# A change to a kernel

A Trainium2 kernel in raw Bass. Each change is traced through the code before it is run; then its result is given, and at the end why.

## The inputs

From the reference program:

~~~python
kernel_name = 'mk_adaln_d1_jaxref_r4_58890e'
_drawn_inputs = setup_inputs
def setup_inputs(seed: int=0):
    np.random.seed(seed)
    _w = jnp.asarray
    def _L0_attn_setup():
        import jax, jax.numpy as jnp
        import numpy as np
        B, T, EMB, HEADS = (4, 512, 256, 16)
        CHUNK = EMB // HEADS
        key = jax.random.key(seed)
        kx, kq, kk, kv, ku = jax.random.split(key, 5)
        s = CHUNK ** (-0.5)
        return {'x': jax.random.normal(kx, (B, T, EMB), jnp.float32), 'Wq': jax.random.normal(kq, (CHUNK, CHUNK), jnp.float32) * s, 'Wk': jax.random.normal(kk, (CHUNK, CHUNK), jnp.float32) * s, 'Wv': jax.random.normal(kv, (CHUNK, CHUNK), jnp.float32) * s, 'Wu': jax.random.normal(ku, (EMB, EMB), jnp.float32) * EMB ** (-0.5), 'bu': jnp.zeros((EMB,), jnp.float32)}
    _L0_attn_in = _L0_attn_setup()
    def _L0_ffn_setup():
        import jax, jax.numpy as jnp
        import numpy as np
        E = 16
        K = 4
        NG = 4
        TG = 2
        SCALE = 2.5
        NORM_TOPK = True
        H = 256
        I = 128
        SH_I = I * 2
        B, S = (2, 512)
        key = jax.random.key(seed)
        ks = jax.random.split(key, 9)
        def w(k, shape, fan_in):
            return jax.random.normal(k, shape, jnp.float32) * (1.0 / np.sqrt(fan_in))
        return {'hidden_states': jax.random.normal(ks[0], (B, S, H), jnp.float32), 'gate_w': w(ks[1], (E, H), H), 'gate_bias': jnp.zeros((E,), jnp.float32), 'Wg': w(ks[2], (E, I, H), H), 'Wu': w(ks[3], (E, I, H), H), 'Wd': w(ks[4], (E, H, I), I), 'Ws_g': w(ks[5], (SH_I, H), H), 'Ws_u': w(ks[6], (SH_I, H), H), 'Ws_d': w(ks[7], (H, SH_I), SH_I)}
    _L0_ffn_in = _L0_ffn_setup()
    _L0_c = _w((lambda *s: np.random.randn(*s).astype(np.float32) * 0.05)(1, 256))
    _L0_wmod = _w((lambda *s: np.random.randn(*s).astype(np.float32) * 0.05)(256, 6 * 256) * 256 ** (-0.5))
    _d = {'L0_attn_x': _L0_attn_in['x'], 'L0_attn_Wq': _L0_attn_in['Wq'], 'L0_attn_Wk': _L0_attn_in['Wk'], 'L0_attn_Wv': _L0_attn_in['Wv'], 'L0_attn_Wu': _L0_attn_in['Wu'], 'L0_attn_bu': _L0_attn_in['bu'], 'L0_ffn_gate_w': _L0_ffn_in['gate_w'], 'L0_ffn_gate_bias': _L0_ffn_in['gate_bias'], 'L0_ffn_Wg': _L0_ffn_in['Wg'], 'L0_ffn_Wu': _L0_ffn_in['Wu'], 'L0_ffn_Wd': _L0_ffn_in['Wd'], 'L0_ffn_Ws_g': _L0_ffn_in['Ws_g'], 'L0_ffn_Ws_u': _L0_ffn_in['Ws_u'], 'L0_ffn_Ws_d': _L0_ffn_in['Ws_d'], 'L0_c': _L0_c, 'L0_wmod': _L0_wmod}
    _x0 = _d['L0_attn_x']
    _d['L0_attn_x'] = jax.random.normal(jax.random.fold_in(jax.random.key(seed), 1), (1, 4096, 256), dtype=_x0.dtype)
    del _x0
    return _d
def setup_inputs(seed=0):
    import zlib
    import numpy as np
    out = dict(_drawn_inputs(seed))
    spreads = {'L0_attn_bu': (0.0, 0.1), 'L0_ffn_gate_bias': (0.0, 0.1)}
    factors = {}
    for name, (base, spread) in spreads.items():
        noise = np.random.default_rng([zlib.crc32(name.encode()), seed]).standard_normal(out[name].shape)
        drawn = base * np.exp(spread * noise) if base else spread * noise
        out[name] = jnp.asarray(drawn.astype(out[name].dtype))
    for name, factor in factors.items():
        out[name] = (out[name] * factor).astype(out[name].dtype)
    return out
~~~

## The kernel

This version passes the check below. Parts that the changes do not touch are left out, as marked.

~~~python
import itertools
from contextlib import ExitStack
import concourse.bass as bass
from concourse import mybir
F32 = mybir.dt.float32
F32R = mybir.dt.float32r
BF16 = mybir.dt.bfloat16
I32 = mybir.dt.int32
ALU = mybir.AluOpType
ACT = mybir.ActivationFunctionType
AX_X = mybir.AxisListType.X
P = 128
T = 4096
D = 256
H = 16
C = D // H
NS = D // P
NT = T // P
BW = 512
NB = T // BW
TPB = BW // P
# ... lines 22 to 25 left out
HG = H // NG4
# ... lines 27 to 32 left out
NG = 4
TG = 2
RSCALE = 2.5
I = 128
U = E + 2
WU = 2 * NS * I + D
EPG = E // NG
XW = D + E + NG
NTILES = (T * TG + NG * (BW - 1)) // BW
# ... lines 42 to 49 left out
        for part in range(3):
            load_k_part(eng, t, d, G, ab, part, c0, c1, which)
def load_k_part(eng, t, d, G, ab, part, c0, c1, which):
    rows = d["ks"][part % 2, HG * C * G:HG * C * (G + 1), c0:c1]
    r0 = RG * ab + C * part
    eng.dma_start(t["K"][G % 2][r0:r0 + C, :, c0:c1].bitcast(F32),
                  rows.rearrange("(p g c) n -> g c p n", g=2, c=C)[ab]).then_inc(which, 16)
def load_q(eng, t, d, n):
    G, j = BLOCKS[n]
    for ab in range(2):
        for part in range(3):
            rows = d["qs"][part // 2, HG * C * G:HG * C * (G + 1), j * BW:(j + 1) * BW]
            r0 = RG * ab + C * part
            eng.dma_start(t["Q"][r0:r0 + C, n % QR, :, :].bitcast(F32),
                          rows.rearrange("(p g c) n -> g c p n", g=2, c=C)[ab]).then_inc(t["s_q"][n % QR], 16)
def stored(eng, t, c):
    eng.wait_ge(t["s_store"][c % 4], 16 * (c // 4 + 1))
def prepare(nc, t, d):
    with ExitStack() as ctx:
        def sb(name, shape, dt):
            return ctx.enter_context(nc.sbuf_tensor(name, shape, dt))
        def sem(name):
            return ctx.enter_context(nc.semaphore(name))
# ... lines 73 to 90 left out
        half = sb("half", [P, NT], F32)
# ... lines 92 to 96 left out
        tp = [ctx.enter_context(nc.psum_tensor(f"tp{i}", [P, BW], F32)) for i in range(2)]
# ... lines 98 to 109 left out
        s_tp, s_hT, s_wbd = sem("transposed"), sem("hT_ready"), sem("wbd_ready")
# ... lines 111 to 114 left out
        with nc.Block() as block:
# ... lines 116 to 142 left out
            def _(pool):
# ... lines 144 to 157 left out
                pool.memset(half[:, :], -0.5).then_inc(s_const, 1)
                pool.wait_ge(s_const, 1)
                def power(g):
                    pool.wait_ge(s_ve, g + 1)
                    c0, c1 = g * GT, (g + 1) * GT
                    pool.tensor_tensor(rstd[:, c0:c1], ve[:, c0:c1], half[:, c0:c1], ALU.pow).then_inc(s_rstd, 1)
# ... lines 164 to 182 left out
            def _(dve):
# ... lines 184 to 197 left out
                def modulation():
                    dve.wait_ge(s_modp, 1)
                    link(dve.tensor_copy(t["mod"][:, 0:4], modp[:, 0:4]))
                    dve.tensor_scalar(t["mod"][:, 2:4], t["mod"][:, 2:4], 1.0, None, ALU.add).then_inc(s_mod, 1)
# ... lines 202 to 219 left out
                def statistics(g):
# ... lines 221 to 228 left out
                    dve.tensor_scalar(ve[:, ts[0]:ts[-1] + 1], mv[:, ts[0]:ts[-1] + 1, 1], EPS, None,
                                      ALU.add).then_inc(s_ve, 1)
                def normalised(b):
                    dve.wait_ge(s_rstd, b // 2 + 1)
                    if b >= 2:
                        dve.wait_ge(s_tp, NS * (b - 1))
# ... lines 235 to 263 left out
            def _(act):
# ... lines 265 to 272 left out
                def modulated(b):
                    for s in range(NS):
                        act.wait_ge(s_tp, NS * b + s + 1)
# ... lines 276 to 286 left out
                for c, (b, s, w) in enumerate(chunks):
# ... lines 288 to 292 left out
                    act.activation(hl[:, c % PR, 0, :], qk[c % QKR][:, :], ACT.Copy).then_inc(s_hi, 1)
# ... lines 294 to 296 left out
            def _(pe):
# ... lines 298 to 306 left out
                def turn(b):
                    pe.wait_ge(s_xn, TPB * (b + 1))
                    for s in range(NS):
# ... lines 310 to 314 left out
                        ins.then_inc(s_tp, 1)
# ... lines 316 to 360 left out
S_RING = 2
# ... lines 362 to 384 left out
def attention_order():
    jobs = []
# ... lines 387 to 399 left out
    ring, sent, asked, weighed = [0], [0], [0], [0]
# ... lines 401 to 407 left out
    def scores(now, most=len(jobs)):
        until = sent[0] + most
        while sent[0] < min(until, len(jobs)) and target(now) >= sent[0] + 1 - 1e-6:
            x, first, last = jobs[sent[0]]
# ... lines 412 to 421 left out
    def closing(now):
        before = len(events)
# ... lines 424 to 490 left out
def attend(nc, t, d):
    with ExitStack() as ctx:
        def sb(name, shape, dt):
            return ctx.enter_context(nc.sbuf_tensor(name, shape, dt))
        def sem(name):
            return ctx.enter_context(nc.semaphore("at_" + name))
# ... lines 497 to 508 left out
        S = [ctx.enter_context(nc.psum_tensor(f"S{i}", [P, 2, BW], F32)) for i in range(S_RING)]
# ... lines 510 to 524 left out
        for kind, e in events:
# ... lines 526 to 532 left out
            def need(name, which, value):
                if value > reached.get(name, 0):
                    reached[name] = value
                    eng.wait_ge(which, value)
# ... lines 537 to 539 left out
        with nc.Block() as block:
# ... lines 541 to 625 left out
            def _(pe):
# ... lines 627 to 634 left out
                for kind, e in events:
# ... lines 636 to 685 left out
                    elif kind == "PV":
# ... lines 687 to 696 left out
                        for a in range(HG):
                            ins = pe.matmul(O[32 * a:32 * a + VC, c0:c1], V[:, G, k, VC * a:VC * (a + 1)],
                                            prob[:, s % NP, a, c0:c1], start=s in FIRST and h == 0,
                                            stop=s in LAST, tile_position=(0, 32 * a),
                                            skip_group_check=True)
                        ins.then_inc(s_pv, 1)
                    elif kind == "MT":
# ... lines 704 to 706 left out
                        pe.transpose(S[slot % S_RING][0:HG * TPB, 0, 0:P], nm[:, n % 2, :],
                                     t["identf"][:, :]).then_inc(s_full, 1)
# ... lines 709 to 717 left out
            def _(act):
                need = needs(act)
                for kind, e in events:
# ... lines 721 to 731 left out
                    elif kind == "X":
# ... lines 733 to 735 left out
                        act.activation(wraw[:, :], ST[i % ST_BANKS][:, 0:D], ACT.Copy).then_inc(s_wl, 16)
                    elif kind == "OD":
# ... lines 738 to 740 left out
                        act.activation(od[:, e % 2, :], O[:, :], ACT.Copy).then_inc(s_od, 1)
# ... lines 742 to 781 left out
def project(nc, t, d, whole):
    with ExitStack() as ctx:
        def sb(name, shape, dt):
            return ctx.enter_context(nc.sbuf_tensor(name, shape, dt))
        def sem(name):
            return whole.enter_context(nc.semaphore(name))
# ... lines 788 to 796 left out
        half = sb("half2", [P, TPB], F32)
# ... lines 798 to 814 left out
        xe = t["xe"]
# ... lines 816 to 832 left out
        def scalar(act):
# ... lines 834 to 836 left out
            def turned(b):
                if b >= 1:
                    act.wait_ge(s_pj, 2 * b)
                for s in range(NS):
                    act.wait_ge(s_tpy, NS * b + s + 1)
                    act.activation(yT[:, s, :], tpy[s][:, :], ACT.Copy).then_inc(s_yT, 1)
# ... lines 843 to 852 left out
            def normed(b):
                for s in range(NS):
                    act.wait_ge(s_tpx, NS * b + s + 1)
                    act.activation(h2[:, b % 2, s, :], tpx[s][:, :], ACT.Copy).then_inc(s_h2, 1)
# ... lines 857 to 870 left out
        def gpsimd(pool):
# ... lines 872 to 879 left out
            pool.memset(half[:, :], -0.5).then_inc(s_half, 1)
# ... lines 881 to 884 left out
            link(pool.tensor_copy(r["earlier"], r["every"]))
# ... lines 886 to 901 left out
            def biased(b):
                pool.wait_ge(s_xg[b], 16)
                pool.tensor_tensor(x_of(b), x_of(b), t["gab"][:, D:2 * D].unsqueeze(1).broadcast_to([P, TPB, D]),
                                   ALU.add).then_inc(s_xb, 1)
# ... lines 906 to 913 left out
        def vector(dve):
# ... lines 915 to 933 left out
            def residual(b):
                dve.wait_ge(s_xb, b + 1)
                for i in range(2):
                    dve.wait_ge(s_pj, 2 * b + i + 1)
                    x = x_of(b)[:, 2 * i:2 * i + 2, :]
                    dve.tensor_tensor(x, x, pj[i][:, :].rearrange("p (a n) -> p a n", a=2),
                                      ALU.add).then_inc(s_x1r, 1)
# ... lines 941 to 950 left out
                dve.tensor_scalar(ve[:, b % 2, :], mv[:, b % 2, :, 1], EPS, None, ALU.add).then_inc(s_ve, 1)
            def modulated(b):
                rows = xe[:, TPB * b:TPB * b + TPB, 0:D]
# ... lines 954 to 960 left out
                dve.tensor_tensor(rows, rows, t["modB"][:, 0, :].unsqueeze(1).broadcast_to([P, TPB, D]),
                                  ALU.add).then_inc(s_xn, 1)
# ... lines 963 to 976 left out
            route(6 * NT)
            dve.nop().then_inc(s_rows, 1)
        def tensor(pe):
            def turn(b):
                for s in range(NS):
                    if b >= 1:
                        pe.wait_ge(s_yT, NS * (b - 1) + s + 1)
                    for i in range(TPB):
                        ins = pe.transpose(tpy[s][:, i * P:(i + 1) * P],
                                           t["y"][:, TPB * b + i, s * P:(s + 1) * P], t["identf"][:, :])
# ... lines 987 to 998 left out
            def normed(b):
                pe.wait_ge(s_xn, b + 1)
                for s in range(NS):
                    if b >= 1:
                        pe.wait_ge(s_h2, NS * (b - 1) + s + 1)
                    for i in range(TPB):
                        ins = pe.transpose(tpx[s][:, i * P:(i + 1) * P],
                                           xe[:, TPB * b + i, s * P:(s + 1) * P], t["identf"][:, :])
# ... lines 1007 to 1034 left out
QT = 4 * TPB
def routing_space(buf):
    sizes = (("sc0", QT * E), ("sc1", QT * E), ("sfc", QT * E), ("left", QT * E), ("earlier", P), ("every", P),
             ("first_row", QT * NG), ("chosen0", QT * NG), ("chosen1", QT * NG), ("gs", QT * NG), ("grank", QT * NG),
             ("gtmp", QT * NG), ("place", QT * NG), ("top", QT * 8), ("wsum", QT), ("both", QT), ("later", QT),
             ("carry", 3 * NG), ("bias", E), ("steps8", NB), ("upto4", NG * NG), ("tile_no", NTILES),
             ("tile_16", NTILES), ("ntile", NG), ("cum", NG), ("skip", NTILES), ("row_f", NTILES))
# ... lines 1042 to 1053 left out
    r["past"] = flat[:, 0:NTILES * NG].rearrange("p (t e) -> p t e", e=NG)
    r["over"] = flat[:, NTILES * NG:NTILES * NG + NG * NB].rearrange("p (e n) -> p e n", n=NB)
    r["all_g"] = flat[:, NTILES * NG + NG * NB:NTILES * NG + NG * NB + NTILES]
    return r
def choose(dve, t, g, s_mask):
# ... lines 1059 to 1062 left out
        ins = dve.memset(grank[:, :, i:i + 1], float(NG - 1 - i))
    yield ins
    yield dve.tensor_tensor(sfc, score, r["bias"].unsqueeze(1).broadcast_to([P, QT, E]), ALU.add)
# ... lines 1066 to 1075 left out
    yield dve.tensor_tensor(gs, gs, gtmp, ALU.add)
    for k in range(1, NG):
        m = NG - k
        yield dve.tensor_tensor(gtmp[:, :, 0:m], gs[:, :, 0:m], gs[:, :, k:NG], ALU.is_ge)
        yield dve.tensor_tensor(grank[:, :, k:NG], grank[:, :, k:NG], gtmp[:, :, 0:m], ALU.add)
        yield dve.tensor_tensor(grank[:, :, 0:m], grank[:, :, 0:m], gtmp[:, :, 0:m], ALU.subtract)
    dve.tensor_scalar(mask, grank, float(TG) - 0.5, None, ALU.is_lt).then_inc(s_mask, 1)
    dve.wait_ge(s_mask, 1)
    yield dve.tensor_tensor(g4, g4, mask.unsqueeze(3).broadcast_to([P, QT, NG, E // NG]), ALU.mult)
    yield dve.tensor_scalar(gtmp, mask, -1.0, -MASKED, ALU.add, ALU.mult)
    yield dve.tensor_tensor(g4, g4, gtmp.unsqueeze(3).broadcast_to([P, QT, NG, E // NG]), ALU.add)
    for i in range(QT):
        ins = dve.max(top[:, i, :], sfc[:, i, :])
# ... lines 1089 to 1091 left out
        ins = dve.match_replace(left[:, i, :], top[:, i, :], sfc[:, i, :], MASKED)
# ... lines 1093 to 1095 left out
    yield dve.tensor_reduce(wsum, score, AX_X, ALU.add)
    yield dve.tensor_scalar(wsum, wsum, 1e-20, None, ALU.add)
    yield dve.reciprocal(wsum, wsum)
    yield dve.tensor_scalar(wsum, wsum, RSCALE, None, ALU.mult)
    xe = t["xe"][:, g * QT:(g + 1) * QT, :]
    dve.tensor_tensor(xe[:, :, D:D + E], score, wsum.unsqueeze(2).broadcast_to([P, QT, E]), ALU.mult)
    slots = xe[:, :, D + E:XW]
    yield dve.tensor_copy(slots[:, :, 0], t["token2"][:, g * QT:(g + 1) * QT])
    for k in range(1, NG):
        yield dve.tensor_tensor(slots[:, :, k], slots[:, :, k - 1], mask[:, :, k - 1], ALU.add)
def count_places(pe, t, g, out):
# ... lines 1107 to 1109 left out
    return pe.matmul(out[:, QT * NG:2 * QT * NG], r["every"], mask, start=False, stop=True, skip_group_check=True)
def place_rows(dve, t, g, counted):
    r = t["routing"]
    place, both, later = r["place"], r["both"], r["later"]
# ... lines 1114 to 1117 left out
    while step < QT:
        dve.tensor_copy(b[:, 0:step, :], a[:, 0:step, :])
        yield dve.tensor_tensor(b[:, step:QT, :], a[:, step:QT, :], a[:, 0:QT - step, :], ALU.add)
# ... lines 1121 to 1123 left out
    dve.tensor_tensor(carry[:, g + 1, :], carry[:, g, :], a[:, QT - 1, :], ALU.add)
    yield dve.tensor_tensor(place, within, r["first_row"], ALU.add)
    yield dve.tensor_tensor(place[:, 1:QT, :], place[:, 1:QT, :], a[:, 0:QT - 1, :], ALU.add)
    if g:
        yield dve.tensor_tensor(place, place, carry[:, g, :].unsqueeze(1).broadcast_to([P, QT, NG]), ALU.add)
    yield dve.tensor_tensor(place, place, r["chosen"][g], ALU.mult)
    yield dve.tensor_reduce(both, place, AX_X, ALU.add)
    yield dve.tensor_reduce(later, place, AX_X, ALU.max)
    yield dve.tensor_tensor(both, both, later, ALU.subtract)
    rows = t["rows"][:, g * QT:(g + 1) * QT, :]
    dve.tensor_copy(rows[:, :, 0], both)
    yield dve.tensor_copy(rows[:, :, 1], later)
def tile_table(dve, t):
    r = t["routing"]
    over, ntile, upto4, cum, past = (r[k] for k in ("over", "ntile", "upto4", "cum", "past"))
# ... lines 1139 to 1141 left out
    yield dve.tensor_reduce(ntile, over, AX_X, ALU.add)
    yield dve.tensor_tensor(upto4, upto4, ntile.unsqueeze(1).broadcast_to([P, NG, NG]), ALU.mult)
    yield dve.tensor_reduce(cum, upto4, AX_X, ALU.add)
    yield dve.tensor_tensor(past, r["tile_no"].unsqueeze(2).broadcast_to([P, NTILES, NG]),
                            cum.unsqueeze(1).broadcast_to([P, NTILES, NG]), ALU.is_ge)
    yield dve.tensor_reduce(r["all_g"], past, AX_X, ALU.add)
    yield dve.tensor_scalar(t["tile_g"][:, :], r["all_g"], float(NG - 1), None, ALU.min)
    dve.tensor_scalar(t["tile_unit"][:, :], t["tile_g"][:, :], float(EPG), None, ALU.mult)
    dve.scalar_tensor_tensor(out=t["tile_cw"][:, :], in0=t["tile_g"][:, :], scalar=float(EPG),
                             in1=r["tile_16"], op0=ALU.mult, op1=ALU.add)
    yield dve.tensor_tensor(past, past, ntile.unsqueeze(1).broadcast_to([P, NTILES, NG]), ALU.mult)
    yield dve.tensor_reduce(r["skip"], past, AX_X, ALU.add)
    yield dve.tensor_tensor(r["skip"], r["tile_no"], r["skip"], ALU.subtract)
    yield dve.tensor_scalar(r["row_f"], r["all_g"], float(T), None, ALU.mult)
# ... lines 1156 to 1171 stand in the diff
    jobs = [("S", b) for b in range(FIRST_S)] + [("R", r) for r in range(NTILES)] \
        + [("S", b) for b in range(FIRST_S, NB)]
    job_of = {job: q for q, job in enumerate(jobs)}
    items, ends = [], []
    for q, (kind, x) in enumerate(jobs):
        n = 2 if kind == "S" else EPG
        items += [(q, k, k == n - 1) for k in range(n)]
        ends.append(len(items))
# ... lines 1180 to 1197 stand in the diff
        def sb(name, shape, dt):
            return ctx.enter_context(nc.sbuf_tensor(name, shape, dt))
        def sem(name):
            return ctx.enter_context(nc.semaphore("ex_" + name))
        whi, wlo, xe = t["whi"], t["wlo"], t["xe"]
        xs = sb("xs", [P, TPB, XW], F32)
        xb = xs[:, :, 0:D]
        hhi = sb("hhi", [P, 2, NS, BW], F32R)
        hlo = sb("hlo", [P, 2, NS, BW], F32R)
# ... lines 1207 to 1222 stand in the diff
        idt = sb("idt", [P, 4, TPB], I32)
# ... lines 1224 to 1236 stand in the diff
        s_wu, s_wd, s_gx, s_pre, s_ab, s_sum = sem("up_copied"), sem("down_copied"), sem("gated"), sem("started"), sem("pair_a"), sem("summed")
        s_route, s_mask, s_table = sem("router_chain"), sem("chosen"), sem("table_ready")
        s_sig, s_x1, s_rows = t["s_sig"], t["s_x1"], t["s_rows"]
        def needs(eng):
            reached = {}
            def need(name, which, value):
                if value > reached.get(name, 0):
                    reached[name] = value
                    eng.wait_ge(which, value)
            return need
        with nc.Block() as block:
            @block.sync
            def _(sp):
                project_sync(sp)
                need = needs(sp)
                def load_block(b):
                    need("pre", s_pre, b)
                    if b == FIRST_S:
                        need("tp", s_tp, written[("C", job_of[("R", NTILES - 1)])])
                        need("idt", s_idt, NTILES)
                    sp.dma_start(xb, d["x1"][b].rearrange("p (i c) -> p i c", c=D)).then_inc(s_xb, 16)
# ... lines 1258 to 1265 stand in the diff
                    row = sp.value_load(t["tile_row"][0:1, r:r + 1], min_val=0, max_val=NG * T)
                    sp.dma_start(xs[:, :, :], d["lists"][bass.ds(row, BW), :].rearrange("(i p) c -> p i c", p=P)
                                 ).then_inc(s_xs, 16)
                def weights(r):
                    need("tpf", s_tpf, use_of[("C", job_of[("R", r)])] + 1)
                    sp.dma_start(d["cwt"][E * r:E * r + E, :], zw[:, :]).then_inc(s_cws, 16)
                    if r + 1 < NTILES:
                        load_tile(r + 1)
                    need("cws", s_cws, 16 * (r + 1))
                    row = sp.value_load(t["tile_cw"][0:1, r:r + 1], min_val=0, max_val=E * NTILES - EPG)
                    for k in range(EPG):
                        need("cu", s_cu, EPG * (r - 1) + k + 1)
                        src = d["cwt"][k:E * NTILES - EPG + k + 1, :][bass.ds(row, 1), :]
                        sp.dma_start(cwb[:, k, :], src.broadcast_to([P, BW])).then_inc(s_cwb[k], 16)
                def load_pair(h):
                    need("sc", s_sc, 16 * TPB * NTILES)
                    need("cu", s_cu, EPG * NTILES)
                    need("d", s_d, ends[job_of[("R", NTILES - 1)]])
                    need("sum", s_sum, h - ring + 1)
                    sp.dma_start(yab[h % ring], d["yr"][BW * h:BW * (h + 1), :].rearrange(
                        "(i p k) c -> p i (k c)", p=P, k=2)).then_inc(s_yab[h % ring], 16)
                def store(b):
                    need("sum", s_sum, 2 * b + 2)
                    sp.dma_start(d["out"][TPB * b:TPB * b + TPB, :, :].rearrange("i p c -> p i c"),
                                 xe[:, TPB * b:TPB * b + TPB, 0:D]).then_inc(s_out, 16)
# ... lines 1291 to 1297 left out
                for r in range(NTILES):
# ... lines 1299 to 1307 left out
                need("out", s_out, 16 * NB)
            @block.gpsimd
            def _(pool):
                project_gpsimd(pool)
                need = needs(pool)
                def copy_up(m):
# ... lines 1314 to 1318 left out
                    for part, w in enumerate((whi, wlo)):
                        pool.tensor_copy(wup[:, m % 2, part, :],
                                         w[:, m % EPG:E - EPG + m % EPG + 1, :][:, bass.ds(unit, 1), 0:2 * NS * I].rearrange(
                                             "p a n -> p (a n)")).then_inc(s_wu, 1)
                def copy_down(m):
                    if m >= 2:
                        need("d", s_d, tile_items[m - 2] + 1)
                    unit = units[m // EPG]
                    for part, w in enumerate((whi, wlo)):
                        pool.tensor_copy(wdn[:, m % 2, part, :],
# ... lines 1329 to 1341 stand in the diff
                units = {}
                def pick_unit(m):
                    if m % EPG == 0:
                        r = m // EPG
                        units[r] = pool.value_load(t["tile_unit"][0:1, r:r + 1], min_val=0, max_val=E - EPG)
                last = EPG * NTILES - 1
                pick_unit(0)
                copy_up(0)
                for m in range(last + 1):
                    if m < last:
# ... lines 1352 to 1361 left out
                for i in range(2, TPB):
                    send(NTILES - 2, i)
                for i in range(TPB):
                    send(NTILES - 1, i)
            @block.tensor
            def _(pe):
                project_tensor(pe)
                need = needs(pe)
                def turn(q):
                    kind, x = jobs[q]
                    if kind == "R":
                        need("xs", s_xs, 16 * (x + 1))
                    need("tpf", s_tpf, use_of[("T", q)])
                    for half in range(NS):
                        for i in range(TPB):
                            rows = xe[:, TPB * x + i, :] if kind == "S" else xs[:, i, :]
                            ins = pe.transpose(tp[:, half, i * P:(i + 1) * P], rows[:, half * P:(half + 1) * P],
                                               t["identf"][:, :])
                        ins.then_inc(s_tp, 1)
                def turn_weights(q):
                    need("tpf", s_tpf, use_of[("C", q)])
# ... lines 1383 to 1396 stand in the diff
                        need("tpf", s_tpf, use_of[("T", q)] + 1)
                    if jobs[q][0] == "R":
                        m = tile_items.index(it)
                        need("wu", s_wu, 2 * (m + 1))
# ... lines 1401 to 1403 left out
                    for gate, bank in ((0, hg[it % 2]), (1, hu[it % 2])):
                        m = 0
                        for half in range(NS):
                            c0 = (gate * NS + half) * I
                            for w, h in ((parts[0], hhi), (parts[0], hlo), (parts[1], hhi)):
                                ins = pe.matmul(bank[:, :], w[:, c0:c0 + I], h[:, q % 2, half, :],
                                                start=(m == 0), stop=(m == 5))
                                m += 1
                    ins.then_inc(s_u, 1)
# ... lines 1413 to 1430 stand in the diff
                need("mask", s_mask, 1)
                count_places(pe, t, 1, counted).then_inc(s_tp, 1)
                need("w0", t["s_w"][0], 16 * 4)
# ... lines 1434 to 1451 stand in the diff
                need = needs(act)
                def high(q):
                    if q >= 2:
                        need("u", s_u, ends[q - 2])
                    for half in range(NS):
# ... lines 1457 to 1467 stand in the diff
                    act.activation(zw[:, :], tp[0:E, 0, :], ACT.Copy).then_inc(s_tpf, 1)
                high(0)
                high(1)
                for it, (q, k, last) in enumerate(items):
                    need("u", s_u, it + 1)
                    need("act", s_act, it - 1)
                    act.activation(sg[:, it % 2, :], hg[it % 2][:, :], ACT.Silu).then_inc(s_sg, 1)
                    if it >= 2:
                        need("d", s_d, it - 1)
# ... lines 1477 to 1491 stand in the diff
                need = needs(dve)
                def low(q):
                    if q >= 2:
                        need("u", s_u, ends[q - 2])
                    for half in range(NS):
                        need("hi", s_hi, NS * q + half + 1)
                        ins = dve.tensor_tensor(hlo[:, q % 2, half, :], tp[:, half, :], hhi[:, q % 2, half, :],
                                                ALU.subtract)
                    ins.then_inc(s_tpf, 1)
                def slots(r):
# ... lines 1502 to 1505 left out
                        scalar=t["tile_g"][:, r:r + 1], in1=xs[:, :, D + E:XW],
                        op0=ALU.is_equal, op1=ALU.mult).then_inc(s_pick, 1)
                    need("pick", s_pick, r + 1)
                    need("idt", s_idt, r - 1)
                    dve.tensor_reduce(slot[:, r % 2, :], pick[:, :, :], AX_X, ALU.add).then_inc(s_slot, 1)
                    need("slot", s_slot, r + 1)
                    if r >= 4:
                        need("sc", s_sc, 16 * TPB * (r - 3))
                    dve.tensor_copy(idt[:, r % 4, :], slot[:, r % 2, :]).then_inc(s_idt, 1)
# ... lines 1515 to 1545 stand in the diff
                    dve.tensor_tensor(rows, rows, yab[h % ring][:, :, D:2 * D], ALU.add).then_inc(s_sum, 1)
                steps = [0]
                def link(ins):
                    steps[0] += 1
# ... lines 1550 to 1554 left out
                need("tp", s_tp, written[("L", 0)])
                for ins in place_rows(dve, t, 1, counted):
                    link(ins)
                dve.nop().then_inc(s_tpf, 1)
# ... lines 1559 to 1564 left out
                for it, (q, k, last) in enumerate(items):
                    kind, x = jobs[q]
                    if kind == "S" and k == 0 and q < final:
                        begin(x)
                    need("u", s_u, it + 1)
                    up = hu[it % 2][:, :]
                    if kind == "R":
                        need(f"cwb{k}", s_cwb[k], 16 * (x + 1))
                        m = tile_items.index(it)
                        dve.tensor_tensor(up, up, cwb[:, k, :], ALU.mult).then_inc(s_cu, 1)
                        need("cu", s_cu, m + 1)
                    need("sg", s_sg, it + 1)
                    dve.tensor_tensor(sg[:, it % 2, :], sg[:, it % 2, :], up, ALU.mult).then_inc(s_pr, 1)
                    need("ahi", s_ahi, it + 1)
                    if it >= 2:
                        need("d", s_d, it - 1)
# ... lines 1581 to 1592 stand in the diff
                for h in range(HALVES):
                    combine(h)
def build(nc, d):
    with ExitStack() as ctx:
        def sb(c, name, shape, dt):
            return c.enter_context(nc.sbuf_tensor(name, shape, dt))
        t = {}
# ... lines 1600 to 1606 stand in the diff
        t["beyond"] = big[:, NT * D:NT * XW]
        t["y"] = big[:, 0:NT * D].rearrange("p (i n) -> p i n", n=D)
        t["xe"] = big[:, :].rearrange("p (i n) -> p i n", n=XW)
        with ExitStack() as mid:
            t["gab"] = sb(mid, "gab", [P, 2 * D], F32)
            t["modB"] = sb(mid, "modB", [P, 2, D], F32)
            with ExitStack() as early:
# ... lines 1614 to 1619 left out
                t["s_piece"] = [early.enter_context(nc.semaphore(f"k0_in{i}")) for i in range(3)]
                t["s_store"] = [early.enter_context(nc.semaphore(f"parts_out{i}")) for i in range(4)]
                t["s_q"] = [early.enter_context(nc.semaphore(f"q_in{i}")) for i in range(QR)]
                t["s_ones"] = [early.enter_context(nc.semaphore(f"k{i}_ones")) for i in range(2)]
                t["V"] = sb(early, "V", [P, NG4, NT, HG * VC], F32)
# ... lines 1625 to 1627 left out
            t["cwb"] = ctx.enter_context(nc.sbuf_tensor("cwb", [P, EPG * BW], F32, side="right"))
            t["routing"] = routing_space(t["cwb"])
            for name, shape, dt in (("token2", [P, NT], F32), ("rows", [P, NT, TG], I32), ("group4", [P, NG], F32),
                                    ("tile_g", [P, NTILES], F32), ("tile_unit", [P, NTILES], I32),
                                    ("tile_row", [P, NTILES], I32), ("tile_cw", [P, NTILES], I32)):
                t[name] = ctx.enter_context(nc.sbuf_tensor(name, shape, dt, side="right"))
            for name in ("whi", "wlo"):
                t[name] = ctx.enter_context(nc.sbuf_tensor(name, [P, U, WU], F32R, side="right"))
            stages = project(nc, t, d, ctx)
        experts(nc, t, d, *stages)
_OUT = ((1, T, D), "float32")
def kernel(**inputs):
# ... lines 1640 to 1664 left out
    d["yr"] = nc.dram_tensor("yr", [2 * T + BW, D], F32).ap()
    d["cwt"] = nc.dram_tensor("cwt", [E * NTILES, BW], F32).ap()
# ... lines 1667 to 1671 left out
~~~

## The check

Each version is built for the chip and then run in the instruction-level simulator with its race detector on. The run must end, and the outputs must be finite and agree with the reference within bounds. A version can fail by a data race, a semaphore race, a deadlock, NaN or inf, wrong values, a read of memory that it has not written, or a refusal by the build. The simulator fills memory that was never written with NaN and refuses most reads of bytes that still belong to an earlier tile.

## Change 1, to the kernel above

~~~diff
--- before.py
+++ after.py
@@ -1156,16 +1156,13 @@
     yield dve.scalar_tensor_tensor(out=r["row_f"], in0=r["skip"], scalar=float(BW), in1=r["row_f"],
                                    op0=ALU.mult, op1=ALU.add)
     yield dve.tensor_scalar(t["tile_row"][:, :], r["row_f"], float(NG * T), None, ALU.min)
-def sent_upto(m):
-    return 16 * 2 * TG * (m // 3 + 1)
 def scatter(pool, t, d, g):
     for n in range(QT * g, QT * (g + 1)):
-        m = n // 2
-        if m >= 2 and n % 2 == 0:
-            pool.wait_ge(t["s_sent"][(m - 2) % 3], sent_upto(m - 2))
+        if n and n % TPB == 0:
+            pool.wait_ge(t["s_sent"], 16 * TG * n)
         for k in range(TG):
             pool.indirect_dma_start(d["lists"], bass.IndirectOffsetOnAxis(ap=t["rows"][:, n, k:k + 1], axis=0),
-                                    t["xe"][:, n, :], None).then_inc(t["s_sent"][m % 3], 16)
+                                    t["xe"][:, n, :], None).then_inc(t["s_sent"], 16)
 FIRST_S = 7
 HALVES = 2 * NB
 def experts(nc, t, d, project_sync, project_scalar, project_gpsimd, project_vector, project_tensor):
@@ -1180,18 +1177,13 @@
     item_of = {(q, k): it for it, (q, k, last) in enumerate(items)}
     tile_items = [it for it, (q, k, last) in enumerate(items) if jobs[q][0] == "R"]
     final = len(jobs) - 1
-    def back_at(q):
-        return 0 if q + 1 == final else 1 if jobs[q + 1][0] == "S" else 2
     weighed_at = {("R", q + 1): 1 for q in range(len(jobs) - 1) if jobs[q + 1][0] == "R"}
     uses = [("L", 0), ("T", 0)]
     for q, k, last in items:
         if k == 0 and q + 1 < len(jobs):
             uses.append(("T", q + 1))
-        if q and k == back_at(q - 1):
-            uses.append(("B", q - 1))
         if ("R", q + 1) in weighed_at and weighed_at["R", q + 1] == k:
             uses.append(("C", q + 1))
-    uses.append(("B", len(jobs) - 1))
     use_of = {use: n for n, use in enumerate(uses)}
     written = {use: n + 1 + sum(x[0] == "T" for x in uses[:n + 1]) for n, use in enumerate(uses)}
     with ExitStack() as ctx:
@@ -1207,16 +1199,15 @@
         sg = sb("sg", [P, 2, BW], F32)
         ahi = sb("ahi", [P, 2, BW], F32R)
         alo = sb("alo", [P, 2, BW], F32R)
-        z = sb("z", [P, NS, BW], F32)
         zw = sb("zw", [E, BW], F32)
-        yo = sb("yo", [P, TPB, D], F32)
+        yo = sb("yo", [P, 2, TPB, D], F32)
         cwb = t["cwb"][:, :].rearrange("p (k n) -> p k n", n=BW)
         wst = sb("wst", [P, 2 * 2 * WU], F32R)
         wup = wst[:, 0:8 * NS * I].rearrange("p (a b n) -> p a b n", a=2, b=2)
         wdn = wst[:, 8 * NS * I:4 * WU].rearrange("p (a b n) -> p a b n", a=2, b=2)
         yab = [cwb[:, 0:2, :], cwb[:, 2:4, :]]
         yab += [wst[:, i * 4 * D:(i + 1) * 4 * D].bitcast(F32).rearrange("p (i n) -> p i n", i=2) for i in range(3)]
-        yab += [yo[:, :, :].rearrange("p i n -> p (i n)").rearrange("p (i n) -> p i n", i=2)]
+        yab += [yo[:, 0, :, :].rearrange("p i n -> p (i n)").rearrange("p (i n) -> p i n", i=2)]
         ring = len(yab)
         pick = sb("pick", [P, TPB, NG], F32)
         slot = sb("slot", [P, 2, TPB], F32)
@@ -1224,13 +1215,12 @@
         tp = ctx.enter_context(nc.psum_tensor("tpe", [P, NS, BW], F32))
         hg = [ctx.enter_context(nc.psum_tensor(f"hg{i}", [P, BW], F32)) for i in range(2)]
         hu = [ctx.enter_context(nc.psum_tensor(f"hu{i}", [P, BW], F32)) for i in range(2)]
-        ya = ctx.enter_context(nc.psum_tensor("ya", [P, NS, BW], F32))
+        ya = ctx.enter_context(nc.psum_tensor("ya", [P, TPB, D], F32))
         counted = tp[:, 0, 0:2 * QT * NG]
-        tok = tp[:, :, :].rearrange("p s (i n) -> p (s i) n", n=D)
         s_xs, s_xb, s_cws = sem("tile_in"), sem("block_in"), sem("cw_out")
         s_cwb = [sem(f"cw_in{k}") for k in range(EPG)]
         s_yab = [sem(f"pair_in{i}") for i in range(6)]
-        s_sc, s_out, s_part = sem("rows_out"), sem("block_out"), sem("part_taken")
+        s_sc, s_out, s_took = sem("rows_out"), sem("block_out"), sem("block_taken")
         s_tp, s_tpf, s_hi = sem("turned"), sem("turned_read"), sem("high")
         s_u, s_d, s_sg, s_pr, s_ahi, s_act = sem("up"), sem("down"), sem("silu"), sem("product"), sem("act_high"), sem("act_low")
         s_cu, s_z, s_pick, s_slot, s_idt = sem("weighted_up"), sem("z_ready"), sem("picked"), sem("slot_sum"), sem("slots")
@@ -1258,8 +1248,7 @@
                 def load_tile(r):
                     if r == 0:
                         need("pre", s_pre, FIRST_S)
-                        for m in range(2 * NB):
-                            need(f"sent{m % 3}", t["s_sent"][m % 3], sent_upto(m))
+                        need("sent", t["s_sent"], 16 * TG * NT)
                     else:
                         need("tp", s_tp, written[("C", job_of[("R", r - 1)])])
                         need("idt", s_idt, r)
@@ -1329,13 +1318,11 @@
                                          w[:, m % EPG:E - EPG + m % EPG + 1, :][:, bass.ds(unit, 1), 2 * NS * I:WU].rearrange(
                                              "p a n -> p (a n)")).then_inc(s_wd, 1)
                 def send(r, i):
-                    if r == NTILES - 1 and i < TPB - 1:
-                        need("part", s_part, i + 1)
-                    else:
-                        need("tpf", s_tpf, use_of[("B", job_of[("R", r)])] + 1)
+                    need("sc", s_sc, 16 * TPB * r)
+                    need("z", s_z, 2 * r + i // 2 + 1)
                     need("idt", s_idt, r + 1)
                     pool.indirect_dma_start(d["yr"], bass.IndirectOffsetOnAxis(ap=idt[:, r % 4, i:i + 1], axis=0),
-                                            yo[:, i, :], None).then_inc(s_sc, 16)
+                                            yo[:, r % 2, i, :], None).then_inc(s_sc, 16)
                 need("rows", s_rows, 2)
                 scatter(pool, t, d, 1)
                 need("table", s_table, 1)
@@ -1383,14 +1370,6 @@
                     for i in range(TPB):
                         ins = pe.transpose(tp[0:E, 0, i * P:(i + 1) * P], xs[:, i, D:D + E], t["identf"][:, :])
                     ins.then_inc(s_tp, 1)
-                def back(q):
-                    need("z", s_z, NS * (q + 1))
-                    need("tpf", s_tpf, use_of[("B", q)])
-                    for i in range(TPB):
-                        for half in range(NS):
-                            ins = pe.transpose(tok[:, i, half * P:(half + 1) * P], z[:, half, i * P:(i + 1) * P],
-                                               t["identf"][:, :])
-                    ins.then_inc(s_tp, 1)
                 def up(it):
                     q, k, last = items[it]
                     if k == 0:
@@ -1413,18 +1392,22 @@
                 def down(it):
                     q, k, last = items[it]
                     need("act", s_act, it + 1)
-                    if k == 0:
-                        need("z", s_z, NS * q)
+                    before, x = jobs[q - 1]
+                    if k == 0 and q and before == "S":
+                        need("took", s_took, x + 1)
                     if jobs[q][0] == "R":
                         m = tile_items.index(it)
                         need("wd", s_wd, 2 * (m + 1))
                         parts = wdn[:, m % 2, 0, :], wdn[:, m % 2, 1, :]
                     else:
                         parts = whi[:, E + k, 2 * NS * I:WU], wlo[:, E + k, 2 * NS * I:WU]
-                    for half in range(NS):
+                    for i in range(TPB):
+                        if k == 0 and q and before == "R" and i % 2 == 0:
+                            need("z", s_z, 2 * x + i // 2 + 1)
                         for m, (w, a) in enumerate(((parts[0], ahi), (parts[0], alo), (parts[1], ahi))):
-                            ins = pe.matmul(ya[:, half, :], w[:, half * P:(half + 1) * P], a[:, it % 2, :],
-                                            start=(k == 0 and m == 0), stop=(last and m == 2))
+                            ins = pe.matmul(ya[:, i, :], a[:, it % 2, i * P:(i + 1) * P], w,
+                                            start=(k == 0 and m == 0 and i % 2 == 0), stop=(last and m == 2),
+                                            skip_group_check=True)
                     ins.then_inc(s_d, 1)
                 need("sig", s_sig, 2)
                 need("rows", s_rows, 1)
@@ -1434,18 +1417,13 @@
                 turn(0)
                 for it, (q, k, last) in enumerate(items):
                     up(it)
-                    if q and 0 < k == back_at(q - 1):
-                        back(q - 1)
                     if it:
                         down(it - 1)
                     if k == 0 and q + 1 < len(jobs):
                         turn(q + 1)
-                    if q and k == 0 == back_at(q - 1):
-                        back(q - 1)
                     if weighed_at.get(("R", q + 1)) == k:
                         turn_weights(q + 1)
                 down(len(items) - 1)
-                back(len(jobs) - 1)
             @block.scalar
             def _(act):
                 project_scalar(act)
@@ -1457,11 +1435,12 @@
                         need("tp", s_tp, written[("T", q)] - 1 + half)
                         act.activation(hhi[:, q % 2, half, :], tp[:, half, :], ACT.Copy).then_inc(s_hi, 1)
                 def collect(q):
+                    kind, x = jobs[q]
                     need("d", s_d, ends[q])
-                    if q:
-                        need("tp", s_tp, written[("B", q - 1)])
-                    for half in range(NS):
-                        act.activation(z[:, half, :], ya[:, half, :], ACT.Copy).then_inc(s_z, 1)
+                    if x >= 2:
+                        need("sc", s_sc, 16 * TPB * (x - 1))
+                    for i in range(0, TPB, 2):
+                        act.activation(yo[:, x % 2, i:i + 2, :], ya[:, i:i + 2, :], ACT.Copy).then_inc(s_z, 1)
                 def weights(q):
                     need("tp", s_tp, written[("C", q)])
                     need("cws", s_cws, 16 * jobs[q][1])
@@ -1477,15 +1456,12 @@
                     need("pr", s_pr, it + 1)
                     act.activation(ahi[:, it % 2, :], sg[:, it % 2, :], ACT.Copy).then_inc(s_ahi, 1)
                     if k == 0:
-                        if jobs[q][0] == "R":
+                        if q and jobs[q - 1][0] == "R":
                             collect(q - 1)
                         if 0 < q < len(jobs) - 1:
                             high(q + 1)
-                        if q and jobs[q][0] == "S":
-                            collect(q - 1)
                     if weighed_at.get(("R", q + 1)) == k:
                         weights(q + 1)
-                collect(len(jobs) - 1)
             @block.vector
             def _(dve):
                 project_vector(dve)
@@ -1515,31 +1491,21 @@
                 def begin(b):
                     rows = xe[:, TPB * b:TPB * b + TPB, 0:D]
                     need("tp", s_tp, written[("T", job_of[("S", b)])])
-                    for m in (2 * b, 2 * b + 1):
-                        need(f"sent{m % 3}", t["s_sent"][m % 3], sent_upto(m))
+                    need("sent", t["s_sent"], 16 * TG * TPB * (b + 1))
                     dve.tensor_tensor(rows, rows, t["gbB"][:, :].unsqueeze(1).broadcast_to([P, TPB, D]),
                                       ALU.mult).then_inc(s_gx, 1)
                     need("xb", s_xb, 16 * (b + 1))
                     need("gx", s_gx, b + 1)
                     dve.tensor_tensor(rows, rows, xb, ALU.add).then_inc(s_pre, 1)
                 def take(q):
-                    kind, x = jobs[q]
-                    need("tp", s_tp, written[("B", q)])
-                    if kind == "S":
-                        need("pre", s_pre, x + 1)
-                        rows = xe[:, TPB * x:TPB * x + TPB, 0:D]
-                        dve.tensor_tensor(rows, rows, tok, ALU.add).then_inc(s_tpf, 1)
-                    else:
-                        need("sc", s_sc, 16 * TPB * x)
-                        if x < NTILES - 1:
-                            dve.tensor_copy(yo[:, :, :], tok).then_inc(s_tpf, 1)
-                        else:
-                            for i in range(TPB):
-                                ins = dve.tensor_copy(yo[:, i, :], tok[:, i, :])
-                                ins.then_inc(s_part if i < TPB - 1 else s_tpf, 1)
+                    x = jobs[q][1]
+                    rows = xe[:, TPB * x:TPB * x + TPB, 0:D]
+                    need("d", s_d, ends[q])
+                    need("pre", s_pre, x + 1)
+                    dve.tensor_tensor(rows, rows, ya[:, :, :], ALU.add).then_inc(s_took, 1)
                 def combine(h):
                     rows = xe[:, 2 * h:2 * h + 2, 0:D]
-                    need("tpf", s_tpf, use_of[("B", job_of[("S", h // 2)])] + 1)
+                    need("took", s_took, h // 2 + 1)
                     need(f"yab{h % ring}", s_yab[h % ring], 16 * (h // ring + 1))
                     dve.tensor_tensor(rows, rows, yab[h % ring][:, :, 0:D], ALU.add).then_inc(s_ab, 1)
                     need("ab", s_ab, h + 1)
@@ -1581,12 +1547,12 @@
                     dve.tensor_tensor(alo[:, it % 2, :], sg[:, it % 2, :], ahi[:, it % 2, :].bitcast(F32),
                                       ALU.subtract).then_inc(s_act, 1)
                     if k == 0:
+                        if q and jobs[q - 1][0] == "S":
+                            take(q - 1)
                         if 0 < q < len(jobs) - 1:
                             low(q + 1)
                             if jobs[q + 1][0] == "R":
                                 slots(jobs[q + 1][1])
-                    if q and k == back_at(q - 1):
-                        take(q - 1)
                     if q == final and k == 0:
                         begin(x)
                 take(final)
@@ -1600,7 +1566,7 @@
         t["identf"] = sb(ctx, "identf", [P, P], F32)
         t["mod"] = sb(ctx, "mod", [P, 4], F32)
         t["gbB"] = sb(ctx, "gbB", [P, D], F32)
-        t["s_sent"] = [ctx.enter_context(nc.semaphore(f"rows_sent{i}")) for i in range(3)]
+        t["s_sent"] = ctx.enter_context(nc.semaphore("rows_sent"))
         t["s_w"] = [ctx.enter_context(nc.semaphore(f"weights_in{i}")) for i in range(2)]
         big = sb(ctx, "big", [P, NT * XW], F32)
         t["h2"] = big[:, 0:NT * D].rearrange("p (b s n) -> p b s n", s=NS, n=BW)
~~~

### Trace

1. Hunks, in the diff's order.
 - `scatter`: three `s_sent` semaphores become one, waited at each fourth `n`.
 - Use list: the `("B", q)` uses of PSUM `tp` disappear, so `use_of` and `written` are renumbered.
 - Buffers: `z` goes, `yo` becomes `[P, 2, TPB, D]`, and `yab[5]` becomes `yo[:, 0]`.
 - PSUM: `ya` becomes `[P, TPB, D]` and `tok` goes; `s_part` becomes `s_took`.
 - `load_tile`: one wait on `s_sent`.
 - `send`: waits on `s_sc` and `s_z`, reads `yo[:, r % 2]`.
 - PE: `back` is removed; `down` swaps its operands, with new waits and start flags.
 - ACT: `collect` copies `ya` to `yo`, for routed jobs only.
 - DVE: `begin`, `take` and `combine` wait on `s_sent`, `s_d` and `s_took`.
 - `build`: `s_sent` becomes a single semaphore.

2. Sizes. NTILES = (8192 + 2044)//512 = 19. Jobs are S0..S6 at q 0..6, R0..R18 at q 7..25, S7 at q 26. An S job has 2 items, an R job 4.

3. Single `s_sent`: can one wait be met by different increments? Pool issues n=0..3, which is 8 DMAs, 128 in all. At n=4 it waits 16*2*4 = 128, the total issued so far. At n=16, the start of g=1, it waits 512; at n=28, 896. The next group starts only after every earlier DMA landed. The Trainium skill on DMA warns that a shared semaphore misleads when a wait can be filled by a later DMA's partial counts; here each threshold equals a full batch behind a barrier. `begin(b)` waits 128*(b+1), and nothing of block b+1 is in flight below it. `load_tile(0)` waits 16*2*32 = 1024, the grand total. Closed by `if n and n % TPB == 0`.

4. Use list of `tp`. It now reads L0, T0, T1, …, T7, C7, T8, C8, …. PE issues `turn(q + 1)` at k==0 and `turn_weights(q + 1)` at k==1, the same order. Each use has one release: the DVE nop for L0, the last `low` subtract for a T, `weights` on ACT for a C. Does the T release cover ACT's read? `low` first waits `s_hi` at `NS * q + half + 1`, so it does. A C cannot be released before its T, because PE waits `use_of[("C", q)]` before writing. `written` counts two increments per T and one otherwise, which matches `turn` and `turn_weights`. All printed B increments and waits go together.

5. `down`, orientation. The lhsT is `a[:, it % 2, i*P:(i+1)*P]`, 128 inner units by 128 tokens; the rhs is `w`, 128 units by 256. The product is 128 tokens by 256 features, token i*128+p, the layout that `tok` had. Both operands are F32R as before, both in SBUF, and N = 256 fits a bank.

6. `down`, bits. PSUM tensors listed are `tpe` 4 KiB, two `hg` and two `hu` of 2 KiB, and `ya` 4 KiB: 16 KiB in total. `ya[:, i, :]` is 1 KiB, so i=0,1 share one bank and i=2,3 the next. Does i=1 lose its sum or add to old data? At k=0, i=0, m=0 start clears the whole bank. The next two matmuls accumulate on columns 0..255. Then i=1, m=0 without start finds clear bits at columns 256..511 and overwrites; m=1,2 add. i=2 starts its own bank. At k=1..3 nothing starts, so all add. The Trainium skill's PSUM page gives just this idiom: the start flag on the first matmul in the bank only, with disjoint columns. Closed by `i % 2 == 0` in the start expression.

7. Reuse of `ya` across jobs. For q=1, k=0, the previous job is S0, so PE waits `s_took` 1; for R0, the previous S6 needs 7. DVE runs `take(q-1)` at the first item of q=1..7, seven increments in order. For R1, PE waits z 1 before i=0 and z 2 before i=2; for S7, 37 and 38. ACT increments `s_z` once per bank pair of tiles, after reading exactly that bank. While ACT reads the second bank PE may write only the first, so there is no collision. q=0 has no reader to wait for, and its first write stands where it stood.

8. Does `down` wait on something behind itself? Take it=14, R0 k=0. At that trip PE does up(14), then down(13), making `s_d` 14 = ends[6]. DVE, after its `alo` of item 14, meets that value in `take(6)` and raises `s_took` to 7. PE at trip 15 does up(15), then down(14) waits 7. For R1 k=0, item 18: ACT after `ahi` of 18 runs collect(7) with ends[7] = 18, given by PE's down(17) in trip 18. `low(q+1)` follows `take` on DVE and waits on PE's turn, which needs neither. The last `take(final)` follows the loop and needs ends[26], given by the trailing `down`.

9. `yo` slots. collect(x) writes `yo[:, x % 2]`; for x>=2 it waits `s_sc` 64*(x-1), so tiles 0..x-2 have landed. x=18 waits 1088, tiles 0..16. `send(r, i)` waits z 2r+1 for i=0,1 and 2r+2 for i=2,3, which are exactly the halves ACT wrote. z reaches 38 for r=18, because collect(25) runs at the first item of S7. No `collect` is needed after the loop, S7 being taken by DVE.

10. Scattered rows of `yr`: could two tiles' padding rows now overlap in flight? Formerly `take` waited 64*x before refilling `yo`. The new first line of `send` waits 64*r, so tile r is issued only once all earlier sends landed. Thresholds on `s_sc` are multiples of 64 and only four DMAs are open at a time.

11. Where Pool's sends stand in its loop is left out. Before, DVE needed all of tile x-1 landed by item k=2 of the job after x. Now ACT needs tile x-2 landed by k=0 of that job. Tile x-2 was formerly needed by k=2 of job x, earlier than now. z also comes no later in the item sequence than the old B release. So the new waits are not tighter, and no cycle follows from them.

12. Memory. `z` took 4096 bytes, `zw` 2048 and `yo` 4096: 10240. Now 2048 + 8192 = 10240, so `wst` does not move. `zw` and the first `yo` half sit on old `z` and `yo` bytes. Could leftover project-phase readers clash? `zw` is first written after turn_weights of R0, which needs `s_xs`, hence all 1024 of `s_sent`, after routing; `yo` later still. `yab[5]` is loaded after `s_sc` 1216, when all sends have read `yo`.

13. `take` and legality. rows is [P, 4, 256] in SBUF and `ya` is its only PSUM input, dtype F32. It waits `s_d` ends[q] and `s_pre` x+1, so `begin`'s add has landed. `combine(h)` waits took h//2+1, up to 8, which the eighth increment of `take(final)` provides. ACT's copy `ya[:, i:i+2, :]` to `yo` is one bank to SBUF, equal shapes.

14. Weighing. No fault was found. The riskiest access is the unstarted matmul into i=1 and i=3 of a shared bank, closed by i=0 and i=2 starting first; next is `yo` reuse, closed by `need("sc", s_sc, 16 * TPB * (x - 1))`. The remaining doubt is the hidden Pool loop. The forecast is a pass.

Verdict before the run: it passes the check (chance of passing: 88 in 100).

### Result

The version passed the check. It also gave the right result on a Trainium2 chip.

## Why change 1 passed

A near version failed with a data race:

~~~text
RaceCondition: Single-core race (core 0)
WRITE(yr) without proper synchronization with prior op WRITE(yr) that updates ex_rows_out0 to 576, but this WRITE only waited on ex_rows_out0 >= 512. Both are SDMA packets (numbered per (queue, engine) ring, over the whole run, in the order their producers registered them): prior is packet #131 on SWDGE queue 0 (qPoolDynamic) engine 14; current is packet #135 on SWDGE queue 0 (qPoolDynamic) engine 14: same ring (engine 14), but no packet from #131 up to (not including) #135 carries DMB or WB, and a bit on the later packet itself orders nothing before it. Remedy: DMB or WB on the earlier packet [cut]
[cut]
~~~

From that version to this one (the hunks that bear on the fault; 2 others are left out):

~~~diff
--- before.py
+++ after.py
@@ -1221,6 +1221,5 @@
         s_cwb = [sem(f"cw_in{k}") for k in range(EPG)]
         s_yab = [sem(f"pair_in{i}") for i in range(6)]
-        s_sc = [sem(f"rows_out{i}") for i in range(2)]
-        s_out, s_took = sem("block_out"), sem("block_taken")
+        s_sc, s_out, s_took = sem("rows_out"), sem("block_out"), sem("block_taken")
         s_tp, s_tpf, s_hi = sem("turned"), sem("turned_read"), sem("high")
         s_u, s_d, s_sg, s_pr, s_ahi, s_act = sem("up"), sem("down"), sem("silu"), sem("product"), sem("act_high"), sem("act_low")
@@ -1321,8 +1319,9 @@
                                              "p a n -> p (a n)")).then_inc(s_wd, 1)
                 def send(r, i):
+                    need("sc", s_sc, 16 * TPB * r)
                     need("z", s_z, 2 * r + i // 2 + 1)
                     need("idt", s_idt, r + 1)
                     pool.indirect_dma_start(d["yr"], bass.IndirectOffsetOnAxis(ap=idt[:, r % 4, i:i + 1], axis=0),
-                                            yo[:, r % 2, i, :], None).then_inc(s_sc[r % 2], 16)
+                                            yo[:, r % 2, i, :], None).then_inc(s_sc, 16)
                 need("rows", s_rows, 2)
                 scatter(pool, t, d, 1)
@@ -1440,5 +1439,5 @@
                     need("d", s_d, ends[q])
                     if x >= 2:
-                        need(f"sc{x % 2}", s_sc[x % 2], 16 * TPB * (x // 2))
+                        need("sc", s_sc, 16 * TPB * (x - 1))
                     for i in range(0, TPB, 2):
                         act.activation(yo[:, x % 2, i:i + 2, :], ya[:, i:i + 2, :], ACT.Copy).then_inc(s_z, 1)
~~~

The easiest place to break was the scatter into `yr`. Double-buffering `yo` lets tile r's rows be ready while tile r-1's rows are still being sent, so buffer reuse alone no longer separates two tiles' writes to `yr`. The line that does is `need("sc", s_sc, 16 * TPB * r)` in `send`. Tile r issues only after all 64*r increments of earlier tiles, and only its own four DMAs are then open.

The near version lacked that line and counted on `s_sc[r % 2]`. The message's 576 is 36 increments of 16, which is the last send of r=16. The 512 is eight even tiles, which `collect(16)` required through `16 * TPB * (x // 2)`. The later write is likely from r=17. It reached `yr` with nothing covering r=16. The message does not name its tile or the rows that overlap; shared padding rows are likely.

The deciding rule comes from the message, and the Trainium skill's DMA page agrees: two DMAs' writes on the same ring are not ordered by the ring alone. The message names a barrier bit on the earlier packet as a remedy; the DMA page gives a kernel author the wait for the earlier DMA's full completion count. Before the change, `take` supplied that order by waiting `16 * TPB * x` ahead of the release that `send` needed. The chip run was right for this version; no chip run of the near version is shown.

The trace in hindsight. The forecast was right, and step 10 decided it: it asked about two tiles' rows in `yr` and closed on the 64*r wait.

Step 11, "by item k=2 of the job after x", is false for x=18: `back_at` returns 0 when `q + 1 == final`, so it was k=0 there. Its conclusion stands.

Step 12, "`zw` and the first `yo` half sit on old `z` and `yo` bytes", is false. In allocation order the first half takes bytes 2048 to 6144, which are upper `z` and all of `zw`; the second half is old `yo`.

Step 11 rested on Pool's left-out loop and step 12 on contiguous placement. The pass settles the deadlock doubt in the simulator; the chip run ended correctly too.

To carry over. When a staging buffer for scattered DMA writes is doubled, check what orders successive batches at the destination, not only reuse of the source slots. If batches may hit the same rows, the later one must be ordered after the earlier one's completion, as `send` does here by waiting for the earlier one's full completion count.
